# Input loads moved from the ScalarE queue to the SP queue, z2 load cut into two halves, and the first centring matmuls placed ahead of the bias matmuls

A Trainium2 kernel in raw Bass, reviewed for correctness before it was run.

## The reference

~~~python
import numpy as np
import jax
import jax.numpy as jnp
def _softmax(x, axis=-1):
    return jax.nn.softmax(x, axis=axis)
def _gelu(x):
    return jax.nn.gelu(x, approximate=True)
def _silu(x):
    return jax.nn.silu(x)
def _sigmoid(x):
    return jax.nn.sigmoid(x)
def _layernorm(x, axis=-1, eps=1e-05):
    m = jnp.mean(x, axis=axis, keepdims=True)
    v = jnp.var(x, axis=axis, keepdims=True)
    return (x - m) / jnp.sqrt(v + eps)
def _scatter_add(tgt, idx, src, axis=0):
    return tgt.at[idx].add(src)
def _segment_sum(src, seg, n):
    return jax.ops.segment_sum(src, seg, n)
kernel_name = 'mk_metaformer_d1_conv_nhwc512_r4_652646'
def setup_inputs(seed: int=0):
    np.random.seed(seed)
    _w = jnp.asarray
    def _rec_inputs():
        import jax
        import jax.numpy as jnp
        _gk = jax.random.key(seed)
        x = -0.000125 + 0.9999 * jax.random.normal(jax.random.fold_in(_gk, 1), (1, 32, 128, 128), jnp.float32)
        return x
    x = _rec_inputs()
    def _L0_conv_setup():
        import jax, jax.numpy as jnp
        import numpy as np
        DZ = 32
        DC = 32
        B, L = (1, 128)
        def _ln(x, w, b, eps=1e-05):
            mu = jnp.mean(x, axis=-1, keepdims=True)
            var = jnp.mean(jnp.square(x - mu), axis=-1, keepdims=True)
            return (x - mu) * jax.lax.rsqrt(var + eps) * w + b
        def _lin(x, w, b):
            return x @ w + b
        key = jax.random.key(seed)
        ks = jax.random.split(key, 32)
        s_z = 1.0 / np.sqrt(DZ)
        s_c = 1.0 / np.sqrt(DC)
        d = {'z1': jax.random.normal(ks[0], (B, DZ, L, L), jnp.float32), 'z2': jax.random.normal(ks[1], (B, DZ, L, L), jnp.float32), 'z3': jax.random.normal(ks[2], (B, DZ, L, L), jnp.float32), 'ln1_w': jnp.ones((DZ,), jnp.float32), 'ln1_b': jnp.zeros((DZ,), jnp.float32), 'ln2_w': jnp.ones((DZ,), jnp.float32), 'ln2_b': jnp.zeros((DZ,), jnp.float32), 'ln3_w': jnp.ones((DZ,), jnp.float32), 'ln3_b': jnp.zeros((DZ,), jnp.float32), 'ln5_w': jnp.ones((DC,), jnp.float32), 'ln5_b': jnp.zeros((DC,), jnp.float32)}
        names = ['l1', 'l2', 'l3', 'l4', 'g1', 'g2', 'g3', 'g4']
        for i, n in enumerate(names):
            d[n + '_w'] = jax.random.normal(ks[3 + i], (DZ, DC), jnp.float32) * s_z
            d[n + '_b'] = jnp.zeros((DC,), jnp.float32)
        d['l5_w'] = jax.random.normal(ks[11], (DC, DZ), jnp.float32) * s_c
        d['l5_b'] = jnp.zeros((DZ,), jnp.float32)
        d['g5_w'] = jax.random.normal(ks[12], (DC, DZ), jnp.float32) * s_c
        d['g5_b'] = jnp.zeros((DZ,), jnp.float32)
        return d
    _L0_conv_all = _L0_conv_setup()
    _L0_conv_in = {k: v for k, v in _L0_conv_all.items() if k in ('z2', 'z3', 'ln1_w', 'ln1_b', 'ln2_w', 'ln2_b', 'ln3_w', 'ln3_b', 'ln5_w', 'ln5_b', 'l1_w', 'l1_b', 'l2_w', 'l2_b', 'l3_w', 'l3_b', 'l4_w', 'l4_b', 'l5_w', 'l5_b', 'g1_w', 'g1_b', 'g2_w', 'g2_b', 'g3_w', 'g3_b', 'g4_w', 'g4_b', 'g5_w', 'g5_b')}
    del _L0_conv_all
    def _L0_ffn_setup():
        import jax, jax.numpy as jnp
        import numpy as np
        B, S, H, E, K = (8, 512, 128, 8, 2)
        key = jax.random.key(seed)
        ks = jax.random.split(key, 6)
        scale = 1.0 / np.sqrt(H)
        return {'x': jax.random.normal(ks[0], (B, S, H), dtype=jnp.float32), 'W_g': jax.random.normal(ks[1], (H, E), dtype=jnp.float32) * scale, 'w1': jax.random.normal(ks[2], (E, H, 4 * H), dtype=jnp.float32) * scale, 'b1': jnp.zeros((E, 4 * H), dtype=jnp.float32), 'w2': jax.random.normal(ks[3], (E, 4 * H, H), dtype=jnp.float32) * (1.0 / np.sqrt(4 * H)), 'b2': jnp.zeros((E, H), dtype=jnp.float32)}
    _L0_ffn_all = _L0_ffn_setup()
    _L0_ffn_in = {k: v for k, v in _L0_ffn_all.items() if k in ('W_g', 'w1', 'b1', 'w2', 'b2')}
    del _L0_ffn_all
    return {'x': x, 'L0_conv_z2': _L0_conv_in['z2'], 'L0_conv_z3': _L0_conv_in['z3'], 'L0_conv_ln1_w': _L0_conv_in['ln1_w'], 'L0_conv_ln1_b': _L0_conv_in['ln1_b'], 'L0_conv_ln2_w': _L0_conv_in['ln2_w'], 'L0_conv_ln2_b': _L0_conv_in['ln2_b'], 'L0_conv_ln3_w': _L0_conv_in['ln3_w'], 'L0_conv_ln3_b': _L0_conv_in['ln3_b'], 'L0_conv_ln5_w': _L0_conv_in['ln5_w'], 'L0_conv_ln5_b': _L0_conv_in['ln5_b'], 'L0_conv_l1_w': _L0_conv_in['l1_w'], 'L0_conv_l1_b': _L0_conv_in['l1_b'], 'L0_conv_l2_w': _L0_conv_in['l2_w'], 'L0_conv_l2_b': _L0_conv_in['l2_b'], 'L0_conv_l3_w': _L0_conv_in['l3_w'], 'L0_conv_l3_b': _L0_conv_in['l3_b'], 'L0_conv_l4_w': _L0_conv_in['l4_w'], 'L0_conv_l4_b': _L0_conv_in['l4_b'], 'L0_conv_l5_w': _L0_conv_in['l5_w'], 'L0_conv_l5_b': _L0_conv_in['l5_b'], 'L0_conv_g1_w': _L0_conv_in['g1_w'], 'L0_conv_g1_b': _L0_conv_in['g1_b'], 'L0_conv_g2_w': _L0_conv_in['g2_w'], 'L0_conv_g2_b': _L0_conv_in['g2_b'], 'L0_conv_g3_w': _L0_conv_in['g3_w'], 'L0_conv_g3_b': _L0_conv_in['g3_b'], 'L0_conv_g4_w': _L0_conv_in['g4_w'], 'L0_conv_g4_b': _L0_conv_in['g4_b'], 'L0_conv_g5_w': _L0_conv_in['g5_w'], 'L0_conv_g5_b': _L0_conv_in['g5_b'], 'L0_ffn_W_g': _L0_ffn_in['W_g'], 'L0_ffn_w1': _L0_ffn_in['w1'], 'L0_ffn_b1': _L0_ffn_in['b1'], 'L0_ffn_w2': _L0_ffn_in['w2'], 'L0_ffn_b2': _L0_ffn_in['b2']}
def reference(x, L0_conv_z2, L0_conv_z3, L0_conv_ln1_w, L0_conv_ln1_b, L0_conv_ln2_w, L0_conv_ln2_b, L0_conv_ln3_w, L0_conv_ln3_b, L0_conv_ln5_w, L0_conv_ln5_b, L0_conv_l1_w, L0_conv_l1_b, L0_conv_l2_w, L0_conv_l2_b, L0_conv_l3_w, L0_conv_l3_b, L0_conv_l4_w, L0_conv_l4_b, L0_conv_l5_w, L0_conv_l5_b, L0_conv_g1_w, L0_conv_g1_b, L0_conv_g2_w, L0_conv_g2_b, L0_conv_g3_w, L0_conv_g3_b, L0_conv_g4_w, L0_conv_g4_b, L0_conv_g5_w, L0_conv_g5_b, L0_ffn_W_g, L0_ffn_w1, L0_ffn_b1, L0_ffn_w2, L0_ffn_b2):
    import jax
    import jax.numpy as jnp
    def _L0_conv_ref(z1, z2, z3, ln1_w, ln1_b, ln2_w, ln2_b, ln3_w, ln3_b, ln5_w, ln5_b, l1_w, l1_b, l2_w, l2_b, l3_w, l3_b, l4_w, l4_b, l5_w, l5_b, g1_w, g1_b, g2_w, g2_b, g3_w, g3_b, g4_w, g4_b, g5_w, g5_b):
        import jax, jax.numpy as jnp
        import numpy as np
        DZ = 32
        DC = 32
        B, L = (1, 128)
        def _ln(x, w, b, eps=1e-05):
            mu = jnp.mean(x, axis=-1, keepdims=True)
            var = jnp.mean(jnp.square(x - mu), axis=-1, keepdims=True)
            return (x - mu) * jax.lax.rsqrt(var + eps) * w + b
        def _lin(x, w, b):
            return x @ w + b
        a = _ln(jnp.transpose(z1, (0, 2, 3, 1)), ln1_w, ln1_b)
        b_ = _ln(jnp.transpose(z2, (0, 2, 3, 1)), ln2_w, ln2_b)
        c = _ln(jnp.transpose(z3, (0, 2, 3, 1)), ln3_w, ln3_b)
        r = a
        z12 = _lin(a, l1_w, l1_b) * jax.nn.sigmoid(_lin(a, g1_w, g1_b))
        z13 = _lin(a, l2_w, l2_b) * jax.nn.sigmoid(_lin(a, g2_w, g2_b))
        p2 = _lin(b_, l3_w, l3_b) * jax.nn.sigmoid(_lin(b_, g3_w, g3_b))
        p3 = _lin(c, l4_w, l4_b) * jax.nn.sigmoid(_lin(c, g4_w, g4_b))
        t1 = jnp.einsum('bikc,bkjc->bijc', p2, z12)
        t2 = jnp.einsum('bikc,bjkc->bjic', p3, z13)
        z = t1 + t2
        z = jax.nn.sigmoid(_lin(r, g5_w, g5_b)) * _lin(_ln(z, ln5_w, ln5_b), l5_w, l5_b)
        z = jax.nn.elu(z)
        return jnp.transpose(z, (0, 3, 1, 2))
    def _L0_ffn_ref(x, W_g, w1, b1, w2, b2):
        import jax, jax.numpy as jnp
        import numpy as np
        B, S, H, E, K = (8, 512, 128, 8, 2)
        logits = jnp.einsum('bsh,he->bse', jax.lax.stop_gradient(x), W_g)
        probs = jax.nn.softmax(logits, axis=-1)
        top_w, top_idx = jax.lax.top_k(probs, K)
        h = jnp.einsum('bsh,ehf->bsef', x, w1) + b1
        h = jax.nn.gelu(h, approximate=False)
        expert_out = jnp.einsum('bsef,efh->bseh', h, w2) + b2
        sel = jnp.take_along_axis(expert_out, top_idx[..., None], axis=2)
        out = jnp.einsum('bskh,bsk->bsh', sel, top_w)
        return out
    def _gn(v, G=32, eps=1e-05):
        B_, H_, W_, C_ = v.shape
        g = v.reshape(B_, H_, W_, G, C_ // G)
        m = jnp.mean(g, axis=(1, 2, 4), keepdims=True)
        s = jnp.var(g, axis=(1, 2, 4), keepdims=True)
        return ((g - m) / jnp.sqrt(s + eps)).reshape(v.shape)
    def _ln_c(v, eps=1e-06):
        m = jnp.mean(v, axis=-1, keepdims=True)
        s = jnp.var(v, axis=-1, keepdims=True)
        return (v - m) / jnp.sqrt(s + eps)
    def _ln_t(v, eps=1e-05):
        m = jnp.mean(v, axis=-1, keepdims=True)
        s = jnp.var(v, axis=-1, keepdims=True)
        return (v - m) / jnp.sqrt(s + eps)
    def _to_tokens(v):
        B_, H_, W_, C_ = v.shape
        return v.reshape(B_, H_ * W_, C_)
    def _from_tokens(t, like):
        return t.reshape(like.shape)
    x = x + _L0_conv_ref(_ln_c(x), L0_conv_z2, L0_conv_z3, L0_conv_ln1_w, L0_conv_ln1_b, L0_conv_ln2_w, L0_conv_ln2_b, L0_conv_ln3_w, L0_conv_ln3_b, L0_conv_ln5_w, L0_conv_ln5_b, L0_conv_l1_w, L0_conv_l1_b, L0_conv_l2_w, L0_conv_l2_b, L0_conv_l3_w, L0_conv_l3_b, L0_conv_l4_w, L0_conv_l4_b, L0_conv_l5_w, L0_conv_l5_b, L0_conv_g1_w, L0_conv_g1_b, L0_conv_g2_w, L0_conv_g2_b, L0_conv_g3_w, L0_conv_g3_b, L0_conv_g4_w, L0_conv_g4_b, L0_conv_g5_w, L0_conv_g5_b)
    t = _to_tokens(x)
    t = t + _L0_ffn_ref(_ln_t(t), L0_ffn_W_g, L0_ffn_w1, L0_ffn_b1, L0_ffn_w2, L0_ffn_b2)
    x = _from_tokens(t, x)
    return x
_drawn_inputs = setup_inputs
def setup_inputs(seed=0):
    import zlib
    import numpy as np
    out = dict(_drawn_inputs(seed))
    spreads = {'L0_conv_ln1_w': (1.0, 0.2),
     'L0_conv_ln1_b': (0.0, 0.1),
     'L0_conv_ln2_w': (1.0, 0.2),
     'L0_conv_ln2_b': (0.0, 0.1),
     'L0_conv_ln3_w': (1.0, 0.2),
     'L0_conv_ln3_b': (0.0, 0.1),
     'L0_conv_ln5_w': (1.0, 0.2),
     'L0_conv_ln5_b': (0.0, 0.1),
     'L0_conv_l1_b': (0.0, 0.1),
     'L0_conv_l2_b': (0.0, 0.1),
     'L0_conv_l3_b': (0.0, 0.1),
     'L0_conv_l4_b': (0.0, 0.1),
     'L0_conv_l5_b': (0.0, 0.1),
     'L0_conv_g1_b': (0.0, 0.387),
     'L0_conv_g2_b': (0.0, 0.441),
     'L0_conv_g3_b': (0.0, 0.406),
     'L0_conv_g4_b': (0.0, 0.519),
     'L0_conv_g5_b': (0.0, 0.385),
     'L0_ffn_b1': (0.0, 0.304),
     'L0_ffn_b2': (0.0, 0.1)}
    factors = {}
    for name, (base, spread) in spreads.items():
        noise = np.random.default_rng([zlib.crc32(name.encode()), seed]).standard_normal(out[name].shape)
        drawn = base * np.exp(spread * noise) if base else spread * noise
        out[name] = jnp.asarray(drawn.astype(out[name].dtype))
    for name, factor in factors.items():
        out[name] = (out[name] * factor).astype(out[name].dtype)
    return out
~~~

## The kernel before

This version passed the check below.

Parts that the change does not touch are left out, as marked.

~~~python
from contextlib import ExitStack
import concourse.bass as bass
from concourse import mybir
ALU = mybir.AluOpType
ACT = mybir.ActivationFunctionType
F32 = mybir.dt.float32
BF16 = mybir.dt.bfloat16
I32 = mybir.dt.int32
AX = mybir.AxisListType
P = 128
C = 32
Q = P // C
CH = P // Q
NCH = 4
SLOTS = 10
GROUPS = [(0, 5), (5, 7), (7, 9), (9, 10)]
E_ = 8
F = 512
K_ = F // P
TOP = 2
TILES = 72
ROWS_ = TILES + 4
BODY = 8
RING = 4
EPS_C, EPS = 1e-6, 1e-5
def build(nc, x, z2, z3, conv_w, conv_b, ln_p, W_g, w1, b1, w2, b2, out):
    with ExitStack() as ctx:
        def sb(name, shape, dt=F32):
            return ctx.enter_context(nc.sbuf_tensor(name, shape, dt))
        def sem(name):
            return ctx.enter_context(nc.semaphore(name))
        bank = [ctx.enter_context(nc.psum_tensor(f"bank{i}", [P, 512], F32)) for i in range(8)]
        X = sb("X", [P, C, P])
        Z23 = sb("Z23", [P, 2, C, P])
        Z2, Z3 = Z23[:, 0], Z23[:, 1]
        ZA = sb("ZA", [P, C, P])
        ZB = sb("ZB", [P, C, P])
        ZD = sb("ZD", [P, P, C])
        p2T = sb("p2T", [P, C, P])
        p3T = sb("p3T", [P, C, P])
        z12, z13 = Z2, Z3
        R = sb("R", [P, SLOTS, Q, C])
        RS = sb("RS", [P, SLOTS, Q, C])
        lnp = sb("lnp", [P, 4, 2])
        lnb = sb("lnb", [P, 4, 96])
        braw = sb("braw", [96, SLOTS, C])
        ZDf = ZD[:].rearrange("p a b -> p (a b)")
# ... lines 48 to 50 left out
        BB = sb("BB", [96, SLOTS * P], BF16)
# ... lines 52 to 71 left out
        NZ = 16
        cen_bank = [0, 1, 4, 5, 6, 7]
        BIAS_BANK = [6, 7, 7, 5, 5]
        BIAS_COL = [0, 0, 128, 0, 256]
        w1s = Z2.rearrange("p c j -> p (c j)")
        w2s = Z3.rearrange("p c j -> p (c j)")
        b1r = sb("b1r", [E_ * K_, P])
        b1T = sb("b1T", [P, E_ * K_])
        b2s = sb("b2s", [P, E_ * P])
        XL = ZB
        XT = p2T
        BH = p3T[:].rearrange("p a b -> p (a b)").bitcast(BF16).rearrange("p (n b) -> p n b", b=P)
        AW = sb("AW", [P, TOP * C, 2, TILES], BF16)
# ... lines 85 to 94 left out
        M_ = sb("M_", [P, C * E_], BF16)
# ... lines 96 to 107 left out
        tile_e = sb("tile_e", [P, ROWS_], I32)
        gix = sb("gix", [P, RING, 1], I32)
        six = sb("six", [P, RING, 1], I32)
        XTf = XT[:].rearrange("p c i -> p (c i)")
        xg = XTf[:, 0:512].rearrange("p (n h) -> p n h", n=RING)
        xgT = XTf[:, 512:768].rearrange("p (n h) -> p n h", n=2)
        hs = XTf[:, 1024:2048].rearrange("p (n f) -> p n f", n=2)
        hg = XTf[:, 2048:3072].rearrange("p (n f) -> p n f", n=2)
        w1t = XTf[:, 3072:4096].rearrange("p (n f) -> p n f", n=2)
        ys = sb("ys", [P, RING, P])
        Y1, Y2 = p2T, p3T
        xrows = nc.dram_tensor("xrows", (C * P, P), F32)
        yrows = nc.dram_tensor("yrows", ((TOP * C + TILES) * P, P), F32)
        g_in = [sem(f"g_in{i}") for i in range(RING)]
        y_in = [sem(f"y_in{i}") for i in range(4)]
        sct = [sem(f"sct{i}") for i in range(RING)]
        s = {n: sem(n) for n in (
            "w_in xr_out tbn tst trs xln txl txlc lgt rt_ rex wk rank vmm ve idx_set te_set cst b1_in b1_turned b1_set "
            "ftx fxc fw1 fm1 fad fge fm2 fy fsi fgi pool_go fin").split()}
        s |= {n: sem(n) for n in (
            "wts_in ones_set r_zero diag_in lnp_in braw_in x_in z2_in z3_in "
            "consts lnb_set bias_mm bsum_set b_step bb_set rs_set mh_set "
            "cenz sqz varz lnz rnz zn "
            "pr2 sg2 gate2 pr3 sg3 gate3 "
            "xbn xst xrs z1 amu acen asq avar ars anorm "
            "t1 t1c pra sga gata g5mm g5s tz tzc ein einc "
            "t5 t5c cen5 sq5 var5 ln5 rn5 norm5 pr5 u5 um5 ue5 y5 x2 out_done").split()}
        block = ctx.enter_context(nc.Block())
        x_v = x.rearrange("a c i j -> i (a c) j")
        out_v = out.rearrange("a c i j -> i (a c) j")
        def rsqrt(act, out, v, ready, count, done, before):
            act.preload_act_table_set("natural_log_exp_and_others")
            act.wait_ge(s[ready], count)
            act.activation(out, v, ACT.Ln).then_inc(s[done], 1)
            act.wait_ge(s[done], before + 1)
            act.activation(out, out, ACT.Exp, scale=-0.5).then_inc(s[done], 1)
        def elu_exp(act, n):
            act.wait_ge(s["um5"], n + 1)
            if n >= 2:
                act.wait_ge(s["y5"], n - 1)
            act.activation(ue[:, n % 2, :], um[:, n % 2, :], ACT.Exp).then_inc(s["ue5"], 1)
        def elu_add(dve, n):
            U = sig5[:, 16 * n:16 * n + 16, :].rearrange("p j c -> p (j c)")
            dve.wait_ge(s["ue5"], n + 1)
            dve.scalar_tensor_tensor(U, ue[:, n % 2, :], -1.0, U, ALU.add, ALU.max).then_inc(s["y5"], 1)
        def x_add(pool, n):
            pool.wait_ge(s["y5"], n + 1)
            xs = X[:, :, 16 * n:16 * n + 16].rearrange("p c j -> p j c")
            pool.tensor_tensor(xs, xs, sig5[:, 16 * n:16 * n + 16, :], ALU.add).then_inc(s["x2"], 1)
        def row_stats(dve, eps, tag, base):
            me, mo, ve, vo = bn[:, :, 1], bn[:, :, 4], bn[:, :, 2], bn[:, :, 5]
            dve.tensor_tensor(st[:, 0, :], me, mo, ALU.add).then_inc(s[tag], 1)
            dve.tensor_tensor(st[:, 1, :], me, mo, ALU.subtract).then_inc(s[tag], 1)
            dve.tensor_tensor(st[:, 3, :], ve, vo, ALU.add).then_inc(s[tag], 1)
            dve.wait_ge(s[tag], base + 3)
            dve.tensor_scalar(st[:, 2, :], st[:, 0, :], 0.5, None, ALU.mult)
            dve.scalar_tensor_tensor(st[:, 4, :], st[:, 1, :], 0.25, st[:, 1, :], ALU.mult, ALU.mult)\
                .then_inc(s[tag], 1)
            dve.tensor_scalar(st[:, 7, :], st[:, 3, :], 1.0 / P, eps, ALU.mult, ALU.add).then_inc(s[tag], 1)
            dve.wait_ge(s[tag], base + 5)
            dve.tensor_tensor(st[:, 5, :], st[:, 7, :], st[:, 4, :], ALU.add).then_inc(s[tag], 1)
        def past(eng, signal, r, n):
            if not isinstance(r, int) or BODY * r + n > 0:
                eng.wait_ge(signal, BODY * r + n)
        expert_of = {}
        def load_experts(eng, r, quad):
            _, vals = nc.values_load_multi_w_load_instructions(
                tile_e[0:1, bass.ds(BODY * r + 4 * quad, 4)], engines=(eng.engine,), min_val=0, max_val=E_ - 1,
                skip_runtime_bounds_check_because="the table's entries are a count of 0 to 8, cut at 7")
            for n, v in enumerate(vals):
                expert_of[4 * quad + n] = v
        def tiles(eng, experts, *stages):
            def body(r, first):
                for n in range(first, BODY):
                    if experts and n == 0:
                        load_experts(eng, r, 0)
                    if experts and n >= 0 and n % 4 == 1:
                        load_experts(eng, r, n // 4 + 1)
                    for stage, ahead in stages:
                        if not isinstance(r, int) or 0 <= BODY * r + n + ahead < TILES:
                            stage(r, n + ahead)
            if experts:
                load_experts(eng, 0, 0)
            body(0, -7)
            with eng.Fori(1, TILES // BODY - 1) as r:
                body(r, 0)
            body(TILES // BODY - 1, 0)
        def logits(pe, n):
            pe.wait_ge(s["txlc"], n + 1)
            for c in range(4 * n, 4 * n + 4):
                mm = pe.matmul(bank[6][:, c * E_:(c + 1) * E_], XT[:, c, :], wg[:], start=True, stop=True)
            mm.then_inc(s["lgt"], 1)
        @block.sync
        def _(sp):
            sp.wait_ge(s["r_zero"], 1)
            for q in range(Q):
                sp.dma_start(R[q * C:(q + 1) * C, :, q, :], conv_w).then_inc(s["diag_in"], 16)
            for q in range(Q):
                sp.dma_start(lnp[q * C:(q + 1) * C, :, :], ln_p).then_inc(s["lnp_in"], 16)
            sp.dma_start(braw[:, :, :], conv_b.partition_broadcast(96)).then_inc(s["braw_in"], 16)
            sp.dma_start(b1r[:], b1.rearrange("e (k f) -> (e k) f", k=K_)).then_inc(s["b1_in"], 16)
            sp.dma_start(wg[:], W_g).then_inc(s["w_in"], 16)
            sp.dma_start(b2s[:], b2.rearrange("e h -> (e h)").partition_broadcast(P)).then_inc(s["w_in"], 16)
            sp.wait_ge(s["ein"], 8)
            sp.dma_start(w1s.rearrange("p (e f) -> p e f", e=E_), w1.rearrange("e h f -> h e f")).then_inc(s["w_in"], 16)
            sp.dma_start(w2s.rearrange("p (e k h) -> p e k h", e=E_, h=P), w2.rearrange("e (k p) h -> p e k h", p=P))\
                .then_inc(s["w_in"], 16)
            xr = xrows.ap().rearrange("(c i) j -> i c j", i=P)
            for n in range(4):
                sp.wait_ge(s["xln"], 8 * n + 8)
                sp.dma_start(xr[:, 8 * n:8 * n + 8, :], XL[:, 8 * n:8 * n + 8, :]).then_inc(s["xr_out"], 16)
            for u in range(RING):
                sp.wait_ge(sct[u], 16 * (TILES // RING))
            yr = yrows.ap()[0:TOP * C * P, :].rearrange("(k c i) j -> k i c j", k=TOP, i=P)
            for n in range(4):
                for k, Y in enumerate((Y1, Y2)):
                    sp.dma_start(Y[:, 8 * n:8 * n + 8, :], yr[k][:, 8 * n:8 * n + 8, :]).then_inc(y_in[n], 16)
            for n in range(4):
                sp.wait_ge(s["fin"], 16 * (n + 1))
                sp.dma_start(out_v[:, 8 * n:8 * n + 8, :], X[:, 8 * n:8 * n + 8, :]).then_inc(s["out_done"], 16)
            sp.wait_ge(s["out_done"], 64)
        @block.gpsimd
        def _(pool):
            pool.memset(ident[:], 0.0).then_inc(s["ones_set"], 1)
            pool.wait_ge(s["ones_set"], 1)
            pool.affine_select(out=ident[:], in_=ident[:], compare_op=ALU.not_equal, fill=1.0, base=0,
                               pattern=[[-1, P]], channel_multiplier=1).then_inc(s["ones_set"], 1)
            pool.memset(lower[:], 1.0).then_inc(s["cst"], 1)
            pool.wait_ge(s["cst"], 1)
            pool.affine_select(out=lower[:], in_=lower[:], compare_op=ALU.is_gt, fill=0.0, base=0,
                               pattern=[[1, P]], channel_multiplier=-1).then_inc(s["cst"], 1)
            imp = dict(allow_small_or_imprecise_dtypes=True)
            pool.iota(iota_w[:], pattern=[[1, P]], base=0, channel_multiplier=0, **imp).then_inc(s["cst"], 1)
            pool.iota(iota_p[:], pattern=[[0, 1]], base=0, channel_multiplier=1, **imp).then_inc(s["cst"], 1)
            pool.iota(spare[:], pattern=[[P, TILES]], base=(TOP * C + 1) * P, channel_multiplier=1, **imp)\
                .then_inc(s["cst"], 1)
            pool.iota(cnum[:], pattern=[[1, TOP * C]], base=1, channel_multiplier=0, **imp).then_inc(s["cst"], 1)
            pool.iota(w8[:], pattern=[[-1, E_]], base=E_, channel_multiplier=0, **imp).then_inc(s["cst"], 1)
            pool.iota(thr[:], pattern=[[P, C]], base=0, channel_multiplier=0, **imp).then_inc(s["cst"], 1)
            for k in range(NCH):
                d = slice(k * CH, (k + 1) * CH)
                pool.wait_ge(s["amu"], 2 * k + 2)
                pool.tensor_tensor(ZA[:, :, d], ZA[:, :, d], mu[:, d].unsqueeze(1).to_broadcast([P, C, CH]),
                                   ALU.subtract).then_inc(s["acen"], 1)
            pool.wait_ge(s["acen"], NCH)
            pool.wait_ge(s["ars"], 2)
            pool.wait_ge(s["bb_set"], 3)
            for k in range(NCH):
                d = slice(k * CH, (k + 1) * CH)
                pool.tensor_tensor(ZD[:, d, :], ZA[:, :, d].rearrange("p c j -> p j c"),
                                   rsd[:, d].unsqueeze(2).to_broadcast([P, CH, C]), ALU.mult).then_inc(s["anorm"], 1)
            for n in range(7):
                x_add(pool, n)
            def gather(r, n):
                pool.wait_ge(s["fgi"], BODY * r + n + 1)
                past(pool, s["ftx"], r, n - RING + 1)
                pool.sem_inc(s["pool_go"], 1)
                pool.indirect_dma_start(out=xg[:, n % RING, :], out_offset=None, in_=xrows.ap(),
                                        in_offset=bass.IndirectOffsetOnAxis(ap=gix[:, n % RING, :], axis=0))\
                    .then_inc(g_in[n % RING], 16)
            def scatter(r, n):
                pool.wait_ge(s["fsi"], BODY * r + n + 1)
                pool.wait_ge(s["fy"], BODY * r + n + 1)
                pool.sem_inc(s["pool_go"], 1)
                pool.indirect_dma_start(out=yrows.ap(), in_=ys[:, n % RING, :], in_offset=None,
                                        out_offset=bass.IndirectOffsetOnAxis(ap=six[:, n % RING, :], axis=0))\
                    .then_inc(sct[n % RING], 16)
            pool.wait_ge(s["xr_out"], 64)
            tiles(pool, False, (gather, 5), (scatter, 0))
        @block.tensor
        def _(pe):
            pe.wait_ge(s["diag_in"], 64)
            pe.wait_ge(s["lnb_set"], 4)
            for n, (g, a, b) in enumerate([(0, 0, 4), (0, 4, 5), (1, 5, 7), (2, 7, 9), (3, 9, 10)]):
                pe.matmul(bank[BIAS_BANK[n]][0:96, BIAS_COL[n]:BIAS_COL[n] + (b - a) * P], lnb[:, g, :],
                          R[:, a:b].rearrange("p s q c -> p (s q c)"), start=True, stop=True).then_inc(s["bias_mm"], 1)
            def centre(g):
                pe.wait_ge(s["z2_in" if g < 8 else "z3_in"], 64)
                if g == 3:
                    pe.wait_ge(s["bsum_set"], 5)
                if g >= 6:
                    pe.wait_ge(s["zn"], g - 5)
                pe.matmul(bank[cen_bank[g % 6]][:, :], cen[:], Z23[:, g // 8, 4 * (g % 8):4 * (g % 8) + 4, :]
                          .rearrange("p i j -> p (i j)"), start=True, stop=True).then_inc(s["cenz"], 1)
            pe.wait_ge(s["consts"], 1)
            centre(0)
            centre(1)
            for g in range(NZ):
                if g + 2 < NZ:
                    centre(g + 2)
                pe.wait_ge(s["sqz"], g + 1)
                if g >= 2:
                    pe.wait_ge(s["lnz"], g - 1)
                pe.matmul(bank[2 + g % 2][:, :], blk[:], sq[:, g % 2, :], start=True, stop=True)\
                    .then_inc(s["varz"], 1)
            def proj(z, tag, a, m, before):
                if before + m >= 4:
                    pe.wait_ge(s["gate2"], min(16, before + m - 3))
                    if before + m - 3 > 16:
                        pe.wait_ge(s["gate3"], before + m - 3 - 16)
                pe.wait_ge(s["zn"], NZ)
                pe.wait_ge(s["bb_set"], 3)
                pe.wait_ge(s["rs_set"], 4)
                for h in range(2):
                    o = bank[4 + m % 4][:, 256 * h:256 * h + 256]
                    pe.matmul(o, z[:, 2 * m + h, :], RS[:, a:a + 2].rearrange("p s q c -> p (s q c)"),
                              start=True, stop=False)
                    mm = pe.matmul(o, pick3[:], BB[:, a * P:(a + 2) * P], start=False, stop=True)
                mm.then_inc(s["pr" + tag], 1)
            for m in range(16):
                proj(Z2, "2", 5, m, 0)
            for m in range(16):
                proj(Z3, "3", 7, m, 16)
            def t1(k):
                pe.wait_ge(s["anorm"], k + 1)
                for h in range(2):
                    n = 2 * k + h
                    if n >= 2:
                        pe.wait_ge(s["t1c"], n - 1)
                    for v in range(4):
                        j0 = (4 * n + v) * 4
                        mm = pe.transpose(bank[n % 2][:, v * P:(v + 1) * P],
                                          ZD[:, j0:j0 + 4, :].rearrange("p j c -> p (j c)"), ident[:])
                    mm.then_inc(s["t1"], 1)
            for k in range(NCH):
                t1(k)
            pe.wait_ge(s["b1_in"], 16)
            pe.wait_ge(s["t1c"], 7)
            pe.transpose(bank[0][:, 0:E_ * K_], b1r[:], ident[0:E_ * K_, 0:E_ * K_]).then_inc(s["b1_turned"], 1)
            for n in range(C):
                pe.wait_ge(s["t1c"], n // 4 + 1)
                if n >= 4:
                    pe.wait_ge(s["gata"], n - 3)
                else:
                    pe.wait_ge(s["gate3"], 13 + n)
                pe.matmul(bank[4 + n % 4][:, :], ZB[:, n, :], RS[:, 0:4].rearrange("p s q c -> p (s q c)"),
                          start=True, stop=False)
                pe.matmul(bank[4 + n % 4][:, :], pick3[:], BB[:, 0:512], start=False, stop=True)\
                    .then_inc(s["pra"], 1)
                g = n // 4
                if n % 4 == 0:
                    if g >= 2:
                        pe.wait_ge(s["g5s"], g - 1)
                o = bank[2 + g % 2][:, (n % 4) * P:(n % 4 + 1) * P]
                pe.matmul(o, ZB[:, n, :], RS[:, 4].rearrange("p q c -> p (q c)"), start=True, stop=False)
                mm = pe.matmul(o, pick3[:], BB[:, 512:640], start=False, stop=True)
                if n % 4 == 3:
                    mm.then_inc(s["g5mm"], 1)
            pe.wait_ge(s["gata"], C)
            for n in range(8):
                pe.wait_ge(s["tzc"] if n >= 2 else s["b1_set"], n - 1 if n >= 2 else 1)
                for v in range(4):
                    mm = pe.transpose(bank[n % 2][:, v * P:(v + 1) * P], z13[:, 4 * n + v, :], ident[:])
                mm.then_inc(s["tz"], 1)
            pe.wait_ge(s["tzc"], 8)
            for n in range(8):
                if n >= 4:
                    pe.wait_ge(s["einc"], n - 3)
                for v in range(4):
                    c = 4 * n + v
                    o = bank[4 + n % 4][:, v * P:(v + 1) * P]
                    pe.matmul(o, p2T[:, c, :], z12[:, c, :], start=True, stop=False)
                    mm = pe.matmul(o, ZDf[:, c * P:(c + 1) * P], p3T[:, c, :], start=False, stop=True)
                mm.then_inc(s["ein"], 1)
            def t5(n):
                pe.wait_ge(s["t5c"] if n else s["einc"], n if n else 8)
                for v in range(4):
                    mm = pe.transpose(bank[0][:, v * P:(v + 1) * P],
                                      Zt[:, 16 * n + 4 * v:16 * n + 4 * v + 4, :].rearrange("p j c -> p (j c)"),
                                      ident[:])
                mm.then_inc(s["t5"], 1)
            def centre5(n):
                pe.wait_ge(s["t5c"], n + 1)
                if n >= 3:
                    pe.wait_ge(s["norm5"], n - 2)
                pe.matmul(bank[1 + n % 3][:, :], cen[:], T5[:, 4 * n:4 * n + 4, :].rearrange("p a b -> p (a b)"),
                          start=True, stop=True).then_inc(s["cen5"], 1)
            def var5(n):
                pe.wait_ge(s["sq5"], n + 1)
                if n >= 2:
                    pe.wait_ge(s["ln5"], n - 1)
                pe.matmul(bank[4 + n % 2][:, :], blk[:], sq[:, n % 2, :], start=True, stop=True).then_inc(s["var5"], 1)
            def proj5(n):
                pe.wait_ge(s["norm5"], n + 1)
                if n >= 2:
                    pe.wait_ge(s["u5"], n - 1)
                for v in range(4):
                    o = bank[6 + n % 2][:, v * P:(v + 1) * P]
                    pe.matmul(o, T5[:, 4 * n + v, :], RS[:, 9].rearrange("p q c -> p (q c)"), start=True, stop=False)
                    mm = pe.matmul(o, pick3[:], BB[:, 9 * P:10 * P], start=False, stop=True)
                mm.then_inc(s["pr5"], 1)
            for n in range(-2, 9):
                for stage, ahead in ((t5, 2), (centre5, 1), (var5, 0), (proj5, -1)):
                    if 0 <= n + ahead < 8:
                        stage(n + ahead)
            for n in range(8):
                pe.wait_ge(s["xln"], 4 * n + 4)
                if n >= 2:
                    pe.wait_ge(s["txlc"], n - 1)
                for v in range(4):
                    mm = pe.transpose(bank[4 + n % 2][:, v * P:(v + 1) * P], XL[:, 4 * n + v, :], ident[:])
                mm.then_inc(s["txl"], 1)
                if n == 0:
                    pe.wait_ge(s["w_in"], 64)
                else:
                    logits(pe, n - 1)
            logits(pe, 7)
            pe.wait_ge(s["wk"], 1)
            pe.wait_ge(s["mh_set"], 14)
            pe.matmul(bank[7][:, 0:256], lower[:], M_[:], start=True, stop=True)
            pe.matmul(bank[7][:, 256:512], ones[:], M_[:], start=True, stop=True).then_inc(s["rank"], 1)
            pe.wait_ge(s["vmm"], 4)
            for n in range(TOP * C):
                mm = pe.matmul(bank[0][:, 0:2 * TILES], BH[:, n, :], AW[:, n].rearrange("p t a -> p (t a)"),
                               start=(n == 0), stop=(n == TOP * C - 1))
            mm.then_inc(s["ve"], 1)
            pe.wait_ge(s["te_set"], 5)
            def x_turn(r, n):
                pe.wait_ge(g_in[n % RING], 16 * (BODY // RING * r + n // RING + 1))
                past(pe, s["fxc"], r, n - 1)
                pe.transpose(bank[n % 2][:, 0:P], xg[:, n % RING, :], ident[:]).then_inc(s["ftx"], 1)
            def up(r, n):
                pe.wait_ge(s["fxc"], BODY * r + n + 1)
                past(pe, s["fad"], r, n - 1)
                pe.wait_ge(s["fw1"], BODY * r + n + 1)
                for k in range(K_):
                    mm = pe.matmul(bank[2 + n % 2][:, k * P:(k + 1) * P], w1t[:, n % 2, k * P:(k + 1) * P],
                                   xgT[:, n % 2, :], start=True, stop=True)
                mm.then_inc(s["fm1"], 1)
            def down(r, n):
                e = expert_of[n]
                pe.wait_ge(s["fge"], BODY * r + n + 1)
                past(pe, s["fy"], r, n - 1)
                for k in range(K_):
                    mm = pe.matmul(bank[6 + n % 2][:, 0:P], hg[:, n % 2, k * P:(k + 1) * P],
                                   w2s[:, bass.ds(e * F + k * P, P)], start=(k == 0), stop=(k == K_ - 1))
                mm.then_inc(s["fm2"], 1)
            tiles(pe, True, (x_turn, 2), (up, 1), (down, 0))
        @block.scalar
        def _(act):
            for q in range(Q):
                act.dma_start(Z2[q * C:(q + 1) * C, :, :], z2[0, :, q * C:(q + 1) * C, :]).then_inc(s["z2_in"], 16)
            act.dma_start(X[:, :, :], x_v).then_inc(s["x_in"], 16)
            for q in range(Q):
                act.dma_start(Z3[q * C:(q + 1) * C, :, :], z3[0, :, q * C:(q + 1) * C, :]).then_inc(s["z3_in"], 16)
            act.preload_act_table_set("natural_log_exp_and_others")
            act.wait_ge(s["mh_set"], 7)
            def square(g):
                act.wait_ge(s["cenz"], g + 1)
                if g >= 2:
                    act.wait_ge(s["varz"], g - 1)
                act.activation(sq[:, g % 2, :], bank[cen_bank[g % 6]][:, :], ACT.Square).then_inc(s["sqz"], 1)
            square(0)
            for g in range(NZ):
                if g + 1 < NZ:
                    square(g + 1)
                act.wait_ge(s["varz"], g + 1)
                if g >= 2:
                    act.wait_ge(s["zn"], g - 1)
                act.activation(sd[:, g % 2, :], bank[2 + g % 2][:, :], ACT.Ln, bias=epsc[:, 0:1])\
                    .then_inc(s["lnz"], 1)
                act.wait_ge(s["lnz"], g + 1)
                act.activation(rn[:, g % 2, :], sd[:, g % 2, :], ACT.Exp, scale=-0.5).then_inc(s["rnz"], 1)
                if g == 10:
                    rsqrt(act, st[:, 6, :], st[:, 5, :], "xst", 6, "xrs", 0)
            def sigma(tag, m, before):
                act.wait_ge(s["pr" + tag], m + 1)
                if m >= 2:
                    act.wait_ge(s["gate" + tag], m - 1)
                elif before:
                    act.wait_ge(s["gate2"], 15 + m)
                act.activation(sg[:, m % 2, :].rearrange("p (h n) -> p h n", h=2),
                               bank[4 + m % 4][:].rearrange("p (h t n) -> p h t n", h=2, t=2)[:, :, 1, :],
                               ACT.Sigmoid).then_inc(s["sg" + tag], 1)
            def t1_copy(n):
                act.wait_ge(s["t1"], n + 1)
                act.activation(ZB[:, 4 * n:4 * n + 4, :].rearrange("p a b -> p (a b)"), bank[n % 2][:, :], ACT.Copy)\
                    .then_inc(s["t1c"], 1)
            for m in range(16):
                sigma("2", m, 0)
                if 8 <= m < 12:
                    k = m - 8
                    act.wait_ge(s["acen"], k + 1)
                    act.activation(ZB[:].rearrange("p a b -> p (a b)")[:, k * CH * C:(k + 1) * CH * C],
                                   ZA[:, :, k * CH:(k + 1) * CH].rearrange("p c j -> p j c"), ACT.Square)\
                        .then_inc(s["asq"], 1)
                if m == 15:
                    rsqrt(act, rsd[:], var[:], "avar", 8, "ars", 0)
            for m in range(16):
                sigma("3", m, 16)
            for n in range(8):
                t1_copy(n)
            act.wait_ge(s["b1_turned"], 1)
            act.activation(b1T[:], bank[0][:, 0:E_ * K_], ACT.Copy).then_inc(s["b1_set"], 1)
            for n in range(C):
                act.wait_ge(s["pra"], n + 1)
                if n >= 2:
                    act.wait_ge(s["gata"], n - 1)
                else:
                    act.wait_ge(s["gate3"], 15 + n)
                act.activation(sg[:, n % 2, :].rearrange("p (h n) -> p h n", h=2),
                               bank[4 + n % 4][:].rearrange("p (h t n) -> p h t n", h=2, t=2)[:, :, 1, :],
                               ACT.Sigmoid).then_inc(s["sga"], 1)
                if n % 4 == 3:
                    g = n // 4
                    act.wait_ge(s["g5mm"], g + 1)
                    act.activation(sig5[:, 16 * g:16 * g + 16, :].rearrange("p j c -> p (j c)"),
                                   bank[2 + g % 2][:, :], ACT.Sigmoid).then_inc(s["g5s"], 1)
            for n in range(8):
                act.wait_ge(s["tz"], n + 1)
                act.activation(ZD[:].rearrange("p a b -> p (a b)")[:, 512 * n:512 * n + 512], bank[n % 2][:, :],
                               ACT.Copy).then_inc(s["tzc"], 1)
            def z_copy(n):
                act.wait_ge(s["ein"], n + 1)
                act.activation(Zt[:, :, 4 * n:4 * n + 4].rearrange("p j c -> p c j"),
                               bank[4 + n % 4][:, :].rearrange("p (c j) -> p c j", c=4), ACT.Copy).then_inc(s["einc"], 1)
            for n in range(8):
                z_copy(n)
            def t5_copy(n):
                act.wait_ge(s["t5"], n + 1)
                act.activation(T5[:, 4 * n:4 * n + 4, :].rearrange("p a b -> p (a b)"), bank[0][:, :],
                               ACT.Copy).then_inc(s["t5c"], 1)
            def square5(n):
                act.wait_ge(s["cen5"], n + 1)
                if n >= 2:
                    act.wait_ge(s["var5"], n - 1)
                act.activation(sq[:, n % 2, :], bank[1 + n % 3][:, :], ACT.Square).then_inc(s["sq5"], 1)
            def rsqrt5(n):
                act.wait_ge(s["var5"], n + 1)
                if n >= 2:
                    act.wait_ge(s["norm5"], n - 1)
                act.activation(sd[:, n % 2, :], bank[4 + n % 2][:, :], ACT.Ln, bias=epsc[:, 0:1]).then_inc(s["ln5"], 1)
                act.wait_ge(s["ln5"], n + 1)
                act.activation(rn[:, n % 2, :], sd[:, n % 2, :], ACT.Exp, scale=-0.5).then_inc(s["rn5"], 1)
            act.preload_act_table_set("natural_log_exp_and_others")
            for n in range(-2, 10):
                for stage, ahead in ((t5_copy, 2), (square5, 1), (rsqrt5, 0)):
                    if 0 <= n + ahead < 8:
                        stage(n + ahead)
# ... lines 547 to 561 left out
            def w1_copy(r, n):
                e = expert_of[n]
                past(act, s["fm1"], r, n - 1)
                act.activation(w1t[:, n % 2, :], w1s[:, bass.ds(e * F, F)], ACT.Copy).then_inc(s["fw1"], 1)
            tiles(act, True, (w1_copy, 2), (gelu, 1))
        @block.vector
        def _(dve):
# ... lines 569 to 586 left out
            for g in range(4):
                dve.tensor_copy(lnb[:, g, :], lnp[:, g, 1:2].to_broadcast([P, 96])).then_inc(s["lnb_set"], 1)
            dve.wait_ge(s["diag_in"], 64)
            for g, (a, b) in enumerate(GROUPS):
                dve.tensor_scalar(RS[:, a:b], R[:, a:b], lnp[:, g, 0:1], None, ALU.mult).then_inc(s["rs_set"], 1)
            dve.wait_ge(s["braw_in"], 16)
            for n, (a, b) in enumerate([(0, 4), (4, 5), (5, 7), (7, 9), (9, 10)]):
                dve.wait_ge(s["bias_mm"], (1, 3, 3, 5, 5)[n])
                dve.tensor_tensor(bsum[:, a:b], bank[BIAS_BANK[n]][0:96, BIAS_COL[n]:BIAS_COL[n] + (b - a) * P]
                                  .rearrange("p (s q c) -> p s q c", q=Q, c=C),
                                  braw[:, a:b].unsqueeze(2).to_broadcast([96, b - a, Q, C]), ALU.add)\
                    .then_inc(s["bsum_set"], 1)
            bs = bsum[:].rearrange("p s q c -> p (s q c)")
            def z1(n):
                dve.wait_ge(s["xrs"], 2)
                for c in range(4 * n, 4 * n + 4):
                    dve.tensor_scalar(ZA[:, c, :], X[:, c, :], st[:, 2, c:c + 1], st[:, 6, c:c + 1],
                                      ALU.subtract, ALU.mult).then_inc(s["z1"], 1)
            for g in range(NZ):
                dve.wait_ge(s["rnz"], g + 1)
                dve.tensor_tensor(Z23[:, g // 8, 4 * (g % 8):4 * (g % 8) + 4, :].rearrange("p i j -> p (i j)"),
                                  bank[cen_bank[g % 6]][:, :], rn[:, g % 2, :], ALU.mult).then_inc(s["zn"], 1)
                if 2 <= g < 10:
                    if g == 2:
                        dve.wait_ge(s["x_in"], 16)
                    for c in range(4 * (g - 2), 4 * (g - 2) + 4):
                        dve.bn_stats(bn[:, c, :], X[:, c, :]).then_inc(s["xbn"], 1)
# ... lines 614 to 678 left out
            def elu_u(n):
# ... lines 680 to 683 left out
                U = sig5[:, 16 * n:16 * n + 16, :].rearrange("p j c -> p (j c)")
# ... lines 685 to 717 left out
            L = bank[6][:, 0:256].rearrange("p (c e) -> p c e", e=E_)
# ... lines 719 to 805 left out
            def add_b2(r, n):
                e = expert_of[n]
                dve.wait_ge(s["fm2"], BODY * r + n + 1)
                dve.tensor_tensor(ys[:, n % RING, :], bank[6 + n % 2][:, 0:P], b2s[:, bass.ds(e * P, P)], ALU.add)\
                    .then_inc(s["fy"], 1)
            tiles(dve, True, (gather_index, 6), (x_copy, 2), (add_b1, 1), (scatter_index, 0), (add_b2, 0))
            for n in range(4):
                dve.wait_ge(y_in[n], 32)
                for k, Y in enumerate((Y1, Y2)):
                    for c in range(8 * n, 8 * n + 8):
                        if k:
# ... lines 817 to 819 left out
def kernel(**inputs):
# ... lines 821 to 825 left out
    arrays = {
        "x": np.asarray(inputs["x"]), "z2": c["z2"], "z3": c["z3"],
        "conv_w": np.stack([c[n + "_w"] for n in names], axis=1),
        "conv_b": np.stack([c[n + "_b"] for n in names]),
# ... lines 830 to 835 left out
    for name, a in arrays.items():
        a = np.ascontiguousarray(a)
        feeds[f"in_{name}"] = a
        args.append(nc.dram_tensor(f"in_{name}", a.shape, mybir.dt.from_np(a.dtype), kind="ExternalInput").ap())
    args.append(nc.dram_tensor("out", (1, C, P, P), F32, kind="ExternalOutput").ap())
# ... lines 841 to 844 left out
~~~

## The change

The change aims to start the z2 centring and normalisation sooner. The loads of z2, x and z3 go to the SP queue, which frees ScalarE at the start, and z2 goes first, ahead of the weight loads. z2 arrives in two halves of 16 rows per partition, so the first four centring matmuls need only the first half. TensorE issues `centre(0)` to `centre(2)` before it waits for the conv weights and runs the bias matmuls.

~~~diff
--- before.py
+++ after.py
@@ -198,14 +198,21 @@
                 mm = pe.matmul(bank[6][:, c * E_:(c + 1) * E_], XT[:, c, :], wg[:], start=True, stop=True)
             mm.then_inc(s["lgt"], 1)
         @block.sync
         def _(sp):
+            for h in range(0, C, C // 2):
+                for q in range(Q):
+                    sp.dma_start(Z2[q * C:(q + 1) * C, h:h + C // 2, :], z2[0, :, q * C + h:q * C + h + C // 2, :])\
+                        .then_inc(s["z2_in"], 16)
             sp.wait_ge(s["r_zero"], 1)
             for q in range(Q):
                 sp.dma_start(R[q * C:(q + 1) * C, :, q, :], conv_w).then_inc(s["diag_in"], 16)
             for q in range(Q):
                 sp.dma_start(lnp[q * C:(q + 1) * C, :, :], ln_p).then_inc(s["lnp_in"], 16)
             sp.dma_start(braw[:, :, :], conv_b.partition_broadcast(96)).then_inc(s["braw_in"], 16)
+            sp.dma_start(X[:, :, :], x_v).then_inc(s["x_in"], 16)
+            for q in range(Q):
+                sp.dma_start(Z3[q * C:(q + 1) * C, :, :], z3[0, :, q * C:(q + 1) * C, :]).then_inc(s["z3_in"], 16)
             sp.dma_start(b1r[:], b1.rearrange("e (k f) -> (e k) f", k=K_)).then_inc(s["b1_in"], 16)
             sp.dma_start(wg[:], W_g).then_inc(s["w_in"], 16)
             sp.dma_start(b2s[:], b2.rearrange("e h -> (e h)").partition_broadcast(P)).then_inc(s["w_in"], 16)
             sp.wait_ge(s["ein"], 8)
@@ -275,15 +282,10 @@
             pool.wait_ge(s["xr_out"], 64)
             tiles(pool, False, (gather, 5), (scatter, 0))
         @block.tensor
         def _(pe):
-            pe.wait_ge(s["diag_in"], 64)
-            pe.wait_ge(s["lnb_set"], 4)
-            for n, (g, a, b) in enumerate([(0, 0, 4), (0, 4, 5), (1, 5, 7), (2, 7, 9), (3, 9, 10)]):
-                pe.matmul(bank[BIAS_BANK[n]][0:96, BIAS_COL[n]:BIAS_COL[n] + (b - a) * P], lnb[:, g, :],
-                          R[:, a:b].rearrange("p s q c -> p (s q c)"), start=True, stop=True).then_inc(s["bias_mm"], 1)
             def centre(g):
-                pe.wait_ge(s["z2_in" if g < 8 else "z3_in"], 64)
+                pe.wait_ge(s["z2_in" if g < 8 else "z3_in"], 128 if 4 <= g < 8 else 64)
                 if g == 3:
                     pe.wait_ge(s["bsum_set"], 5)
                 if g >= 6:
                     pe.wait_ge(s["zn"], g - 5)
@@ -291,10 +293,16 @@
                           .rearrange("p i j -> p (i j)"), start=True, stop=True).then_inc(s["cenz"], 1)
             pe.wait_ge(s["consts"], 1)
             centre(0)
             centre(1)
+            centre(2)
+            pe.wait_ge(s["diag_in"], 64)
+            pe.wait_ge(s["lnb_set"], 4)
+            for n, (g, a, b) in enumerate([(0, 0, 4), (0, 4, 5), (1, 5, 7), (2, 7, 9), (3, 9, 10)]):
+                pe.matmul(bank[BIAS_BANK[n]][0:96, BIAS_COL[n]:BIAS_COL[n] + (b - a) * P], lnb[:, g, :],
+                          R[:, a:b].rearrange("p s q c -> p (s q c)"), start=True, stop=True).then_inc(s["bias_mm"], 1)
             for g in range(NZ):
-                if g + 2 < NZ:
+                if 0 < g < NZ - 2:
                     centre(g + 2)
                 pe.wait_ge(s["sqz"], g + 1)
                 if g >= 2:
                     pe.wait_ge(s["lnz"], g - 1)
@@ -444,13 +452,8 @@
                 mm.then_inc(s["fm2"], 1)
             tiles(pe, True, (x_turn, 2), (up, 1), (down, 0))
         @block.scalar
         def _(act):
-            for q in range(Q):
-                act.dma_start(Z2[q * C:(q + 1) * C, :, :], z2[0, :, q * C:(q + 1) * C, :]).then_inc(s["z2_in"], 16)
-            act.dma_start(X[:, :, :], x_v).then_inc(s["x_in"], 16)
-            for q in range(Q):
-                act.dma_start(Z3[q * C:(q + 1) * C, :, :], z3[0, :, q * C:(q + 1) * C, :]).then_inc(s["z3_in"], 16)
             act.preload_act_table_set("natural_log_exp_and_others")
             act.wait_ge(s["mh_set"], 7)
             def square(g):
                 act.wait_ge(s["cenz"], g + 1)
~~~

## The check

The check is the build for the chip, then a run in the instruction-level simulator with its race detector on. The run must end, and the outputs must be finite and agree with the reference within bounds. The ways it can end:

A. it passes
B. a data race: two accesses to the same memory (SBUF, PSUM or DRAM) that nothing orders, a PSUM bank conflict among them
C. a semaphore race: a wait that different increments can meet, or an increment or clear that is not ordered with a wait and can change what the wait sees
D. deadlock or hang: instructions wait on each other for ever, whether the build finds the cycle, the simulator stops, or the run times out
E. NaN or inf turns up in an output or on the way
F. wrong values: finite, but they differ from the reference by more than the check allows
G. a read of memory that was never written or still holds another tile's data, or an access out of bounds
H. the build refuses the kernel: no space, an operand or instruction that the hardware rules do not allow, or a check of the builder such as low-precision accumulation
I. the chip stops the program with an error

## The review, before the run

**Least trusted place: `z2_in`.** SP issues eight DMAs back to back, each with `.then_inc(s["z2_in"], 16)`. Four carry rows 0–15 (h = 0) and four carry rows 16–31 (h = 16). Nothing waits between them, so up to 128 increments are in flight at once.

`centre(g)` for g < 4 waits for 64, and only g = 4..7 waits for 128. The value 64 is meant to say "all four h = 0 loads have landed". The semaphore only counts. Any 64 of the 128 increments satisfy the wait, including those of h = 16 loads.

The Trainium skill's "DMA: Bandwidth & Descriptors" says that a DMA's up to 16 engines finish independently, that completion is not FIFO per issuing queue, and that in-flight DMAs should not share a semaphore. With 16 engines per load, eight engines that finish all eight loads give 8 × 8 = 64 while the other eight have landed nothing. `centre(0)` would then read rows 0–3 of partitions not yet loaded. Being on one SP queue does not repair this.

The old code had four loads and waited for 64, the full total. The kernel elsewhere keeps full totals or one semaphore per chunk: `y_in[n]` is four semaphores for loads on one queue, each waited at 32. `diag_in`, `xr_out` and `w_in` are waited at their totals. `z2_in` at 64 is the only visible partial wait over concurrent DMAs. A race detector that checks which increments can meet a wait should report this.

**Other uses of the same loads.**
- g = 4..7 waits for 128, the full count, so it is safe.
- g ≥ 8 waits for `z3_in` at 64, four loads in all, so it is safe.
- `x_in` is one DMA, waited at 16 before `bn_stats`, so it is safe.

**Indices.** `range(0, C, C // 2)` gives h = 0 and 16. `Z2[q*C + c, h + r]` takes `z2[0, c, q*C + h + r]`, the same map as before. `centre(g)` reads rows 4g..4g+3, so g = 0..3 stays within the first half. Shapes agree at [32, 16, 128].

**Trip counts.** `centre(0..2)` runs ahead of the loop. `if 0 < g < NZ - 2` then runs `centre(3)` to `centre(15)` for g = 1..13. Each runs once and in order, so `cenz` still reaches 16.

**PSUM.** `centre(0)`, `(1)` and `(2)` write banks 0, 1 and 4. The bias matmuls write 6, 7, 7, 5, 5, so nothing overlaps. `centre(3)` is the first to reuse a bias bank, bank 5, and still has `pe.wait_ge(s["bsum_set"], 5)`. Banks 6 and 7 follow it in program order. From g = 6 the `zn` wait, g − 5, guards reuse as before.

**Deadlock.**
- TensorE now waits for `consts` and `z2_in` before the bias matmuls. The z2 loads precede SP's first wait, `r_zero`.
- No visible code increments `consts`, and the `zn` loop has always needed it through `cenz`. That leaves the omitted VectorE lines before `lnb_set`. A `bias_mm` wait there would already have hung the old kernel.
- VectorE's `bias_mm` waits are met after `centre(2)`, which needs nothing from the bias sums.
- `square(0)` and `square(1)` need only `cenz` 1 and 2.
- SP issues X and Z3 before `sp.wait_ge(s["ein"], 8)`, so there is no cycle.

**Engine and DMA rules.** These are plain fp32 copies on SP, which is allowed. X makes 4096 runs of 512 bytes, far below the descriptor limit. Z2, Z3 and X have no writer before their loads.

**Numerics.** The arithmetic is unchanged.

**Residual doubt.** A checker that treats loads on one queue as completing in order would accept the wait. One that follows only memory would call this a data race on Z2.

A 12%, B 11%, C 71%, D 2%, E 1%, F 1%, G 1%, H 1%, I 0%.

Forecast: C

## The result

The version failed with a semaphore race.

~~~text
SemaphoreRace: PE (I-479) waits for semaphore $152 z2_in >= 64, which can be met by SP (I-52) (incremented it to 16), SP (I-53) (incremented it to 32), SP (I-54) (incremented it to 48), SP (I-55) (incremented it to 64) and also by SP (I-56) (incremented it to 80), SP (I-57) (incremented it to 96), SP (I-58) (incremented it to 112), SP (I-59) (incremented it to 128): on hardware the wait may pass after either.
~~~

## The repair

A later version passed the same check. Against the failing version:

~~~diff
--- before.py
+++ after.py
@@ -119,19 +119,19 @@
         xrows = nc.dram_tensor("xrows", (C * P, P), F32)
         yrows = nc.dram_tensor("yrows", ((TOP * C + TILES) * P, P), F32)
         g_in = [sem(f"g_in{i}") for i in range(RING)]
         y_in = [sem(f"y_in{i}") for i in range(4)]
         sct = [sem(f"sct{i}") for i in range(RING)]
         s = {n: sem(n) for n in (
             "w_in xr_out tbn tst trs xln txl txlc lgt rt_ rex wk rank vmm ve idx_set te_set cst b1_in b1_turned b1_set "
             "ftx fxc fw1 fm1 fad fge fm2 fy fsi fgi pool_go fin").split()}
         s |= {n: sem(n) for n in (
-            "wts_in ones_set r_zero diag_in lnp_in braw_in x_in z2_in z3_in "
+            "wts_in ones_set r_zero diag_in lnp_in braw_in x_in z2a_in z2b_in z3_in "
             "consts lnb_set bias_mm bsum_set b_step bb_set rs_set mh_set "
             "cenz sqz varz lnz rnz zn "
             "pr2 sg2 gate2 pr3 sg3 gate3 "
             "xbn xst xrs z1 amu acen asq avar ars anorm "
             "t1 t1c pra sga gata g5mm g5s tz tzc ein einc "
             "t5 t5c cen5 sq5 var5 ln5 rn5 norm5 pr5 u5 um5 ue5 y5 x2 out_done").split()}
         block = ctx.enter_context(nc.Block())
         x_v = x.rearrange("a c i j -> i (a c) j")
         out_v = out.rearrange("a c i j -> i (a c) j")
@@ -196,19 +196,19 @@
             pe.wait_ge(s["txlc"], n + 1)
             for c in range(4 * n, 4 * n + 4):
                 mm = pe.matmul(bank[6][:, c * E_:(c + 1) * E_], XT[:, c, :], wg[:], start=True, stop=True)
             mm.then_inc(s["lgt"], 1)
         @block.sync
         def _(sp):
             for h in range(0, C, C // 2):
                 for q in range(Q):
                     sp.dma_start(Z2[q * C:(q + 1) * C, h:h + C // 2, :], z2[0, :, q * C + h:q * C + h + C // 2, :])\
-                        .then_inc(s["z2_in"], 16)
+                        .then_inc(s["z2b_in" if h else "z2a_in"], 16)
             sp.wait_ge(s["r_zero"], 1)
             for q in range(Q):
                 sp.dma_start(R[q * C:(q + 1) * C, :, q, :], conv_w).then_inc(s["diag_in"], 16)
             for q in range(Q):
                 sp.dma_start(lnp[q * C:(q + 1) * C, :, :], ln_p).then_inc(s["lnp_in"], 16)
             sp.dma_start(braw[:, :, :], conv_b.partition_broadcast(96)).then_inc(s["braw_in"], 16)
             sp.dma_start(X[:, :, :], x_v).then_inc(s["x_in"], 16)
             for q in range(Q):
                 sp.dma_start(Z3[q * C:(q + 1) * C, :, :], z3[0, :, q * C:(q + 1) * C, :]).then_inc(s["z3_in"], 16)
@@ -278,19 +278,19 @@
                 pool.sem_inc(s["pool_go"], 1)
                 pool.indirect_dma_start(out=yrows.ap(), in_=ys[:, n % RING, :], in_offset=None,
                                         out_offset=bass.IndirectOffsetOnAxis(ap=six[:, n % RING, :], axis=0))\
                     .then_inc(sct[n % RING], 16)
             pool.wait_ge(s["xr_out"], 64)
             tiles(pool, False, (gather, 5), (scatter, 0))
         @block.tensor
         def _(pe):
             def centre(g):
-                pe.wait_ge(s["z2_in" if g < 8 else "z3_in"], 128 if 4 <= g < 8 else 64)
+                pe.wait_ge(s["z2a_in" if g < 4 else "z2b_in" if g < 8 else "z3_in"], 64)
                 if g == 3:
                     pe.wait_ge(s["bsum_set"], 5)
                 if g >= 6:
                     pe.wait_ge(s["zn"], g - 5)
                 pe.matmul(bank[cen_bank[g % 6]][:, :], cen[:], Z23[:, g // 8, 4 * (g % 8):4 * (g % 8) + 4, :]
                           .rearrange("p i j -> p (i j)"), start=True, stop=True).then_inc(s["cenz"], 1)
             pe.wait_ge(s["consts"], 1)
             centre(0)
             centre(1)
~~~

## Why

**The fault.** SP issues eight loads in a row, with no wait between them, and all of them count on one semaphore: `sp.dma_start(Z2[q * C:(q + 1) * C, h:h + C // 2, :], ...)` with `.then_inc(s["z2_in"], 16)`. The loops give h = 0 for the first four loads and h = 16 for the last four. In program order they take `z2_in` to 16, 32, 48, 64 and then to 80, 96, 112, 128.

TensorE waits with `pe.wait_ge(s["z2_in" if g < 8 else "z3_in"], 128 if 4 <= g < 8 else 64)`. For g = 0 to 3 the number is 64. Only in program order does 64 mean "the h = 0 half is in". All eight loads may be in flight when the wait is reached, and the semaphore does not record which load an increment came from.

The tool says exactly this. It lists I-52 to I-55, whose values 16 to 64 fit the four h = 0 loads, and then "and also by" I-56 to I-59, at 80 to 128, which fit the four h = 16 loads. A wait that two different sets of increments can meet is a semaphore race. The message does not say which `centre` call I-479 belongs to. `centre(0)` is the first in code order, and g = 1, 2 and 3 carry the same wait.

**How 64 can be reached early.** Each load moves 32 partitions, so by the DMA skill page's rule for choosing engines it runs on 16 engines, each giving +1. If eight engines finish their share of all eight loads while the other eight have landed nothing, the count is 8 × 8 = 64. The wait passes with half the shares of the h = 0 loads still missing.

The wait at 128 has no such doubt, because 128 is the full total. In the kernel before, four loads were waited for at 64, also the full total. Splitting the load in two turned that same 64 into a partial count.

**The repair.** Three places work together:
- `z2_in` becomes `z2a_in z2b_in` in the semaphore list.
- The loads increment `s["z2b_in" if h else "z2a_in"]`, so each semaphore receives 4 × 16 = 64.
- The wait becomes `s["z2a_in" if g < 4 else "z2b_in" if g < 8 else "z3_in"]` at 64, now the full total in every case.

`centre(g)` reads rows 4g to 4g + 3 of `Z2`, so g < 4 stays in rows 0–15 and g = 4 to 7 in rows 16–31. Each half is guarded by its own semaphore. This is a cure: the only way to 64 is for all four loads of that half to land, and the early start on the first half is kept.

No line of the repair is unrelated. The rest of the change stays in the version that passed: z2, X and Z3 on the SP queue, and `centre(0)` to `centre(2)` ahead of the bias matmuls.

**Not settled.** The run stopped at this message, so it does not show whether a memory race on `Z2` would have been reported as well, nor whether any value came out wrong.

## On a chip

It could do harm on a chip: `centre(0)` to `centre(2)` could read rows of `Z2` that have not landed and feed wrong data to the normalisation of z2. This rests on the Trainium skill's "DMA: Bandwidth & Descriptors", which reports stale reads on trn2 in a test program when in-flight DMAs shared one semaphore; this kernel was not run on a chip.

## The review in hindsight

The review named the fault and its letter. The deciding step was to set the wait against the total of the increments: "Any 64 of the 128 increments satisfy the wait, including those of h = 16 loads." The tool's list of I-52 to I-55 "and also by" I-56 to I-59 says the same.

Two further steps made this firm. It refused the excuse of a single queue ("Being on one SP queue does not repair this"). It also compared the kernel's other waits: `y_in[n]` has a semaphore per chunk, and `w_in` is waited at its total, which left `z2_in` at 64 as the only visible partial wait over concurrent DMAs.

Of the places it closed as safe, the PSUM banks of the reordered matmuls, the `cenz` count and the order of the SP loads are unchanged in the version that passed.

## What to carry to other kernels

When a change splits a load into pieces so that a consumer can start early, add up all increments that can be in flight on the semaphore, on top of those known to have landed, and compare the sum with each wait. A wait below that sum does not say which of the pieces in flight has landed, even when all pieces come from one queue. Give each piece its own semaphore and wait for its full total, as `z2a_in` and `z2b_in` do here.
